# A change to a kernel

A Trainium2 kernel in raw Bass. Each change is traced through the code before it is run; then its result is given, and at the end why.

## The inputs

The reference program's inputs, by name, type and shape:

~~~text
L0_attn_x: float32 [1, 4096, 256]
L0_attn_W_kqv: float32 [256, 768]
L0_ffn_gate_weight: float32 [64, 256]
L0_ffn_e_bias: float32 [64]
L0_ffn_w1: float32 [64, 128, 256]
L0_ffn_w2: float32 [64, 256, 128]
L0_ffn_w3: float32 [64, 128, 256]
L0_ffn_shared_gate: float32 [256, 256]
L0_ffn_shared_up: float32 [256, 256]
L0_ffn_shared_down: float32 [256, 256]
L0_c: float32 [1, 256]
L0_wmod: float32 [256, 1536]
L1_attn_w_q: float32 [16, 16, 16]
L1_attn_w_k: float32 [16, 16, 16]
L1_attn_w_v: float32 [16, 16, 16]
L1_ffn_Wq: float32 [256, 512]
L1_ffn_Wk: float32 [256, 512]
L1_ffn_Wv: float32 [256, 512]
L1_ffn_Wqa: float32 [256, 64]
L1_ffn_Wqb: float32 [64, 512]
L1_ffn_Wka: float32 [256, 64]
L1_ffn_Wkb: float32 [64, 512]
L1_ffn_Wg1a: float32 [256, 16]
L1_ffn_Wg1b: float32 [16, 512]
L1_ffn_bg1: float32 [512]
L1_ffn_Wg2a: float32 [256, 16]
L1_ffn_Wg2b: float32 [16, 512]
L1_ffn_bg2: float32 [512]
L1_ffn_We: float32 [256, 4]
L1_ffn_Wga: float32 [256, 64]
L1_ffn_Wgb: float32 [64, 512]
L1_ffn_norm_w: float32 [64]
L1_ffn_Wo: float32 [512, 256]
L1_c: float32 [1, 256]
L1_wmod: float32 [256, 1536]
~~~

## The kernel

This version passes the check below. Parts that the changes do not touch are left out, as marked.

~~~python
from contextlib import ExitStack, contextmanager
import concourse.bass as bass
from concourse import mybir
P = 128
T = 4096
D = 256
KD = D // P
NT = T // P
CH = 512
NC = T // CH
TC = CH // P
LN_EPS = 1e-5
# ... lines 13 to 21 left out
E = 64
F = 128
FS = 256
CAP = 256
TOPK = 8
NGRP, GE, TOPG = 8, 8, 4
ROUTE_SCALE = 2.5
SLOTS = E * CAP
PAY = D + E
TAKEN = -1e30
SPARE = P
# ... lines 33 to 36 left out
    def sem(name):
        taken.append(nc.alloc_semaphore(prefix + name))
        return taken[-1]
# ... lines 40 to 48 left out
        sem = ctx.enter_context(fresh_semaphores(nc, "mod_"))
# ... lines 50 to 163 left out
def chunk_pairs(body, chunks=NC):
# ... lines 165 to 171 left out
def project_heads(nc, xres, mod, ident, x_in, w_in, q_laid, k_laid, v_aug, k_aux, q_aux):
    with ExitStack() as ctx:
        sb = lambda n, s, d=F32: ctx.enter_context(nc.sbuf_tensor("proj_" + n, s, d))
        pb = lambda n, s, d=F32: ctx.enter_context(nc.psum_tensor("proj_" + n, s, d))
        sem = ctx.enter_context(fresh_semaphores(nc, "proj_"))
# ... lines 177 to 196 left out
        with nc.Block() as block:
            @block.sync
            def _(sp):
                x_view = x_in.rearrange("a (n p) d -> p (a n) d", p=P)
                sp.dma_start(w[:, :, :], w_in.rearrange("(k p) n -> p k n", p=P)).then_inc(w_loaded, 16)
                with sp.Fori(0, NC // 2) as t:
# ... lines 203 to 208 left out
                with sp.Fori(0, NC // 2) as t:
# ... lines 210 to 218 left out
                for i in range(2):
                    for b in range(NB):
                        sp.wait_ge(parts_stored[i][b], 16 * NPART * (NC // 2))
                sp.wait_ge(aux_set, 32)
            @block.gpsimd
            def _(pool):
# ... lines 225 to 230 left out
                with pool.Fori(0, NC // 2) as t:
# ... lines 232 to 235 left out
                for i in range(2):
                    pool.wait_ge(v_stored[i], 16 * (NC // 2))
# ... lines 238 to 317 left out
STEPS = NG * NC
# ... lines 319 to 329 left out
    def __init__(self, eng, semaphore, base=0, passed=None, always=False):
        self.eng, self.semaphore, self.base, self.n, self.passed, self.always = eng, semaphore, base, 0, passed, always
# ... lines 332 to 337 left out
class Routing:
    def __init__(self, keep):
# ... lines 340 to 353 left out
        self.best, self.mask, self.maskb = sb("best", [P, TC, TOPK]), sb("mask", [P, TC, E]), sb("maskb", [P, TC, E], BF16)
        self.wsum, self.ranks = sb("wsum", [P, TC]), sb("ranks", [P, 2, TC, E])
        self.key8, self.none8 = sb("key8", [P, TC, TOPK]), sb("none8", [P, TC, TOPK])
        self.now = sb("now", [P, TC, TOPK], I32)
# ... lines 358 to 382 left out
def normalised_rows(eng, link, r, x, mod):
    h = r.pay[:, :, 0:D]
    for j in range(TC):
        last = eng.tensor_scalar(r.pay[:, j, 0:D], x(j), r.aggr[:, j, 0:1], r.rstd[:, j:j + 1], ALU.subtract, ALU.mult)
    link(last)
    link(eng.tensor_tensor(h, h, every_tile(mod[:, CB, :]), ALU.mult))
    return eng.tensor_tensor(h, h, every_tile(mod[:, SB, :]), ALU.add)
def pair_extremes(dve, link, r, high, low, n):
    (h0, l0), (h1, m1, l1) = (high[0], low[0]), (high[1], high[2], low[1])
    dve.tensor_tensor(h1[:, :, :], h0[:, :, 0:n], h0[:, :, n:2 * n], ALU.max)
    dve.tensor_tensor(m1[:, :, :], h0[:, :, 0:n], h0[:, :, n:2 * n], ALU.min)
    link(dve.tensor_tensor(l1[:, :, :], l0[:, :, 0:n], l0[:, :, n:2 * n], ALU.max))
    link(dve.tensor_tensor(l1[:, :, :], l1[:, :, :], m1[:, :, :], ALU.max))
def group_extremes(dve, link, r):
    link(dve.tensor_tensor(r.biased[:, :, :], r.scores[:, :, :], every_tile(r.bias[:, :]), ALU.add))
    v = r.biased[:, :, :].rearrange("p n (g e) -> p (n g) e", g=NGRP)
    dve.tensor_tensor(r.hi[:, :, :], v[:, :, 0:4], v[:, :, 4:8], ALU.max)
    link(dve.tensor_tensor(r.lo[:, :, :], v[:, :, 0:4], v[:, :, 4:8], ALU.min))
    pair_extremes(dve, link, r, (r.hi, r.hi2, r.mid2), (r.lo, r.lo2), 2)
def group_order(dve, link, r):
    pair_extremes(dve, link, r, (r.hi2, r.hi3, r.mid3), (r.lo2, r.lo3), 1)
    link(dve.tensor_tensor(r.gsum[:, :, :].rearrange("p n (g a) -> p (n g) a", a=1), r.hi3[:, :, :], r.lo3[:, :, :],
                           ALU.add))
    other = r.gsum[:, :, :].unsqueeze(2).to_broadcast([P, TC, NGRP, NGRP])
    own = r.gsum[:, :, :].unsqueeze(3).to_broadcast([P, TC, NGRP, NGRP])
    dve.tensor_tensor(r.ahead[:, :, :, :], other, own, ALU.is_gt)
    return dve.tensor_tensor(r.tied[:, :, :, :], other, own, ALU.is_equal)
def open_groups(eng, link, r):
    link(eng.tensor_tensor(r.tied[:, :, :, :], r.tied[:, :, :, :],
                           r.below[:, :, :].unsqueeze(1).to_broadcast([P, TC, NGRP, NGRP]), ALU.mult))
    link(eng.tensor_tensor(r.ahead[:, :, :, :], r.ahead[:, :, :, :], r.tied[:, :, :, :], ALU.add))
    for w in (4, 2):
        link(eng.tensor_tensor(r.ahead[:, :, :, 0:w], r.ahead[:, :, :, 0:w], r.ahead[:, :, :, w:2 * w], ALU.add))
    link(eng.tensor_tensor(r.rank[:, :, :], r.ahead[:, :, :, 0], r.ahead[:, :, :, 1], ALU.add))
    link(eng.tensor_scalar(r.rank[:, :, :], r.rank[:, :, :], float(TOPG), None, ALU.is_lt))
    return eng.tensor_tensor(r.open[:, :, :].rearrange("p n (g e) -> p n g e", g=NGRP),
                             r.biased[:, :, :].rearrange("p n (g e) -> p n g e", g=NGRP),
                             r.rank[:, :, :].unsqueeze(3).to_broadcast([P, TC, NGRP, GE]), ALU.mult)
def best_experts(dve, link, r):
    for n in range(TC):
        last = dve.max(out=r.best[:, n, :], in_=r.open[:, n, :])
    link(last, held=True)
    for n in range(TC):
        last = dve.match_replace(out=r.picked[:, n, :], in_to_replace=r.best[:, n, :], in_values=r.open[:, n, :],
                                 imm_value=TAKEN)
    link(last)
def expert_mask(dve, r):
    dve.tensor_scalar(r.mask[:, :, :], r.picked[:, :, :], TAKEN, None, ALU.is_equal)
    return dve.tensor_scalar(r.maskb[:, :, :], r.picked[:, :, :], TAKEN, None, ALU.is_equal)
def weight_sums(dve, link, r):
    link(dve.tensor_reduce(r.wsum[:, :], r.pay[:, :, D:D + E], AX, ALU.add))
    link(dve.tensor_scalar_add(r.wsum[:, :], r.wsum[:, :], 1e-20))
    return dve.reciprocal(r.wsum[:, :], r.wsum[:, :])
def weights_and_places(eng, link, r, ahead_here, in_tiles):
    weights = r.pay[:, :, D:D + E]
    base, pos, fits = r.biased, r.picked, r.open
    link(eng.tensor_scalar(r.wsum[:, :], r.wsum[:, :], ROUTE_SCALE, None, ALU.mult))
    eng.tensor_tensor(weights, weights, r.wsum[:, :].unsqueeze(2).to_broadcast([P, TC, E]), ALU.mult)
    link(eng.tensor_tensor(base[:, 1, :], in_tiles[:, 0, :], r.taken[:, :], ALU.add))
    eng.tensor_tensor(pos[:, 0, :], ahead_here[:, 0, :], r.taken[:, :], ALU.add)
    for n in range(2, TC):
        link(eng.tensor_tensor(base[:, n, :], in_tiles[:, n - 1, :], base[:, n - 1, :], ALU.add))
    eng.tensor_tensor(r.taken[:, :], in_tiles[:, TC - 1, :], base[:, TC - 1, :], ALU.add)
    link(eng.tensor_tensor(pos[:, 1:TC, :], ahead_here[:, 1:TC, :], base[:, 1:TC, :], ALU.add))
    link(eng.tensor_scalar(fits[:, :, :], pos[:, :, :], float(CAP), None, ALU.is_lt))
    eng.tensor_tensor(fits[:, :, :], fits[:, :, :], r.mask[:, :, :], ALU.mult)
    link(eng.tensor_tensor(pos[:, :, :], pos[:, :, :], every_tile(r.first_row[:, :]), ALU.add))
    return eng.tensor_tensor(pos[:, :, :], pos[:, :, :], fits[:, :, :], ALU.mult)
def chosen_slots(dve, link, r):
    for n in range(TC):
        last = dve.max(out=r.key8[:, n, :], in_=r.picked[:, n, :])
    link(last)
    link(dve.tensor_scalar(r.none8[:, :, :], r.key8[:, :, :], 0.0, None, ALU.is_equal))
    link(dve.scalar_tensor_tensor(out=r.key8[:, :, :], in0=r.none8[:, :, :], scalar=r.spare[:, 0:1],
                                  in1=r.key8[:, :, :], op0=ALU.mult, op1=ALU.add))
    return dve.tensor_scalar_add(r.now[:, :, :], r.key8[:, :, :], -1.0)
def send_rows(pool, r, x_rows, scattered, pace=None):
    for n in range(TC):
        for k in range(TOPK):
            if pace is not None:
# ... lines 463 to 469 stand in the diff
    pool.memset(r.onesb[:, :], 1.0).then_inc(const_set, 1)
    pool.memset(r.taken[:, :], 0.0).then_inc(const_set, 1)
    pool.memset(r.power[:, :], -0.5).then_inc(const_set, 1)
    pool.memset(r.eps[:, :], LN_EPS).then_inc(const_set, 1)
    pool.wait_ge(const_set, 6)
    pool.affine_select(out=r.below[:, :, :], in_=r.below[:, :, :], compare_op=ALU.is_ge, fill=1.0, base=0,
                       pattern=[[-1, NGRP], [1, NGRP]], channel_multiplier=0).then_inc(const_set, 1)
    pool.affine_select(out=r.prior[:, :], in_=r.prior[:, :], compare_op=ALU.is_ge, fill=1.0, base=0,
                       pattern=[[-1, P]], channel_multiplier=1).then_inc(const_set, 1)
    pool.iota(r.first_row[:, :], pattern=[[CAP, E]], base=1, channel_multiplier=0,
              allow_small_or_imprecise_dtypes=True).then_inc(const_set, 1)
# ... lines 481 to 488 stand in the diff
INVERT_AT, DIVIDE_AT, STATS_AT, MEANS_AT = (0, 24), ((0, 27), (0, 30), (0, 33), (0, 36)), (
    (0, 43), (0, 46), (0, 49), (0, 52)), (0, 55)
ONE_MORE_AT, SIGMOID_AT = (1, 26), ((1, 29), (1, 34), (1, 39), (1, 44))
BIASED_AT, HALVES_AT, QUARTERS_AT, SECOND_AT, PAIRS_AT, LAST_SECOND_AT, GROUP_SUM_AT, AHEAD_AT, TIED_AT = (
    (1, 49), (1, 52), (1, 55), (1, 57), (1, 59), (1, 61), (1, 63), (2, 1), (2, 4))
BEST_AT, REPLACE_AT, MASK_AT, MASKB_AT = ((2, 11), (2, 13)), ((2, 15), (2, 18)), (2, 20), (2, 22)
WSUM_AT, WSUM_SAFE_AT, WSUM_INVERSE_AT = (2, 26), (2, 28), (2, 29)
KEYS_AT, NONE_AT, SPARE_AT, NOW_AT = ((2, 40), (2, 42)), (2, 44), (2, 45), (2, 46)
def unit_at(k):
    return AHEAD + 2 * k + 1
def extras_ahead(g, u):
    return sum(1 for xg, xk in EXTRA if xg < g or xg == g and unit_at(xk) < u)
def unit_place(c, g, d, u):
    ahead = g + d - 1
    if isinstance(c, int) and NG * c + ahead < 0:
        return u
    block, row = c + ahead // NG, ahead % NG
    place = UNITS * (NG * c + g + d) + u
    if isinstance(block, int) and block == 0:
        return place
    return place + len(EXTRA) * (block - 1) + extras_ahead(row, u)
def extra_place(c, i):
    g, k = EXTRA[i]
    return UNITS * (NG * c + g + 1) + unit_at(k) + 1 + len(EXTRA) * (c - 1) + i
def extra_behind(c, g, d, u, back):
    ahead = g + d - 1
    for i, (xg, xk) in enumerate(EXTRA):
        if c + ahead // NG >= 1 and xg == ahead % NG and unit_at(xk) + back == u:
            return i
    return None
def extra_buffer(i):
    return (unit_at(EXTRA[i][1]) + 1 + i) % 2
DVE_LINKS, POOL_LINKS = 18, 19
SENT = 16 * TC * TOPK
def bias_attention(nc, q_laid, k_laid, m_rows, v_aug, x_rows, y_rows, hT_rows, xres, mod, ident, r, slots, w_router, e_bias):
    with ExitStack() as ctx:
        sb = lambda n, s, d=F32: ctx.enter_context(nc.sbuf_tensor("attn_" + n, s, d))
        pb = lambda n, s, d=F32: ctx.enter_context(nc.psum_tensor("attn_" + n, s, d))
        sem = ctx.enter_context(fresh_semaphores(nc, "attn_"))
        keys = [sb(f"keys{i}", [P, NPR, T], F32R) for i in range(2)]
        quer = [sb(f"quer{g}", [P, NPR, CH], F32R) for g in range(NG)]
        vals = sb("vals", [P, NT, HG * VW])
        probs = [sb(f"probs{i}", [P, HG, CH]) for i in range(2)]
        zeros = sb("zeros", [P, PAY])
        raw = sb("raw", [P, TC, H0, HD0 + 1])
        mpart = [sb(f"mpart{i}", [P, KB, TC * HG]) for i in range(2)]
        mmax, mrows, mturned = sb("mmax", [P, TC * HG]), sb("mrows", [P, ROWS], F32R), sb("mturned", [P, ROWS])
        ps_max = [pb(f"ps_max{i}", [P, 2, CH]) for i in range(2)]
        ps_exp = [pb(f"ps_exp{i}", [P, CH]) for i in range(EB)]
        ps_out = pb("ps_out", [P, CH])
        half = lambda h: slice(h * HALF, h * HALF + KROWS)
        k_loaded = [[sem(f"k_loaded{i}{b}") for b in range(4)] for i in range(2)]
        q_loaded = [sem(f"q_loaded{g}") for g in range(NG)]
        v_loaded = [sem(f"v_loaded{b}") for b in range(4)]
        unit_summed, unit_read, max_ready, high_ready, low_ready, rows_turned, rows_stored, rows_loaded = (
            sem(n) for n in ("unit_summed", "unit_read", "max_ready", "high_ready", "low_ready", "rows_turned",
                             "rows_stored", "rows_loaded"))
        score_ready, exp_done, pv_done, o_copied, sp_passed, pool_passed, dve_passed = (
            sem(n) for n in ("score_ready", "exp_done", "pv_done", "o_copied", "sp_passed", "pool_passed", "dve_passed"))
        zeros_set, cleared, w_loaded, const_set = (sem(n) for n in ("zeros_set", "cleared", "w_loaded", "const_set"))
        (dve_step, pool_step, heads_set, x_added, stats_set, pay_set, h_stored, extra_read, scored, opened, mask_set,
         weighted, wsum_set, pos_set, slots_set) = (
            sem(n) for n in ("dve_step pool_step heads_set x_added stats_set pay_set h_stored extra_read scored opened mask_set "
                             "weighted wsum_set pos_set slots_set").split())
        scattered = [sem(f"scattered{i}") for i in range(2)]
        LK, LQ, LR = 6 * 16, 6 * 16, 2 * 16
        summed = lambda c, i: extra_place(c, i) + 1
        read = lambda c, i: len(EXTRA) * (c - 1) + i + 1
        with nc.Block() as block:
            @block.sync
            def _(sp):
                def load_keys(g, b):
                    i, n = g % 2, slice(b * QUART * P, (b + 1) * QUART * P)
                    for h in range(2):
                        src = k_laid[g * HG + h:(g + 1) * HG:2, :, n].rearrange("a r n -> r a n")
                        at = h * HALF
                        for to, rows in ((AUX, slice(AUX, LAID)), (LAID, slice(AUX, AUX + HD0)), (0, slice(0, AUX))):
                            sp.dma_start(keys[i][at + to:at + to + rows.stop - rows.start, :, n].bitcast(F32),
                                         src[rows]).then_inc(k_loaded[i][b], 16)
                def load_queries(c, g):
# ... lines 569 to 614 left out
                with sp.Fori(0, NC - 1) as c:
                    for g in range(NG):
                        step(c, g, False)
                for g in range(NG):
                    step(NC - 1, g, True)
            @block.gpsimd
            def _(pool):
# ... lines 622 to 627 left out
                for b in range(SLOTS // step_rows):
                    pool.wait_ge(unit_read, 2 + UNITS + 16 * (b + 1))
                    pool.dma_start(x_rows[b * step_rows:(b + 1) * step_rows, :].rearrange("(p r) d -> p r d", p=P),
                                   zeros[:, :].unsqueeze(1).to_broadcast([P, CLEAR_ROWS, PAY])).then_inc(cleared, 16)
                pool.dma_start(y_rows[SLOTS:SLOTS + SPARE, :], zeros[:, 0:D]).then_inc(cleared, 16)
                pool.wait_ge(cleared, 16 * (SLOTS // step_rows + 1))
                pool.wait_ge(w_loaded, 32)
                def route(c):
# ... lines 636 to 658 left out
                    def two_under_way(i):
                        if i >= 2:
                            hold(pool, scattered[i % 2], SENT // 2 * (c - 1) + 16 * (i // 2), pool_passed)
                    send_rows(pool, r, x_rows, scattered, two_under_way)
                    for i in range(2):
                        hold(pool, scattered[i], SENT // 2 * c, pool_passed)
                    assert link.n == POOL_LINKS, link.n
                with pool.Fori(1, NC) as c:
                    route(c)
            @block.scalar
            def _(act):
# ... lines 670 to 722 left out
                for c in range(1, NC):
# ... lines 724 to 727 left out
            def _(dve):
# ... lines 729 to 909 left out
                for c in range(1, NC - 1):
                    chunk(c)
                chunk(NC - 1, NG - 1)
# ... lines 913 to 917 left out
            def _(pe):
# ... lines 919 to 983 left out
                                               r.wr[:, k, :], start=(k == 0), stop=(k == KD - 1))
                    else:
                        pe.wait_ge(mask_set, c)
                        pe.matmul(ps[:, 0, 0:TC * E], r.prior[:, :], r.maskb[:, :, :], start=True, stop=True)
                        mm = pe.matmul(ps[:, 0, TC * E:2 * TC * E], r.onesb[:, :], r.maskb[:, :, :], start=True, stop=True)
                    mm.then_inc(unit_summed, 1)
                def step(c, g, first=False, left=2, routing=True):
                    before = (c + (g - 1) // NG, (g - 1) % NG)
                    for k in range(NT):
                        u = AHEAD + 2 * k
                        d = 1 if u < UNITS else 2
                        ahead = left >= d
                        u %= UNITS
                        for q in range(2):
                            for h in range(2):
                                score(c, g, k, 2 * q + h)
                                if ahead:
                                    mm = unit_half(c, g, d, u + q, 1 - h)
                            if ahead:
                                mm.then_inc(unit_summed, 1)
                            if k >= 1:
                                products(c, g, k - 1, q)
                            elif not first:
                                products(*before, NT - 1, q)
                        if routing and (g, k) in EXTRA:
                            extra(c, EXTRA.index((g, k)))
                pe.wait_ge(w_loaded, 32)
                pe.wait_ge(const_set, ROUTE_CONSTANTS)
                for u in range(UNITS):
                    unit(0, 0, 0, u)
                for u in range(AHEAD):
                    unit(0, 0, 1, u)
                for g in range(NG):
                    step(0, g, first=g == 0, routing=False)
                for c in range(1, NC - 1):
                    for g in range(NG):
                        step(c, g)
                for g in range(NG):
                    step(NC - 1, g, left=min(2, NG - 1 - g))
                for q in range(2):
                    products(NC - 1, NG - 1, NT - 1, q)
def bias_constants():
    import numpy as np
    def rounded(a):
        bits = a.view(np.uint32)
        return ((bits + 0x7FF + ((bits >> 12) & 1)) & np.uint32(0xFFFFF000)).view(np.float32)
    base = np.float32((2.0 ** 8) ** (1.0 / H0))
    slopes = np.array([np.float32(1.0 / base ** (i + 1)) for i in range(H0)], np.float32)
    bias = slopes[:, None] * (np.arange(T, dtype=np.float32) - np.float32(T - 1))[None, :]
    k_aux = np.zeros((H0, AUX, T), np.float32)
    q_aux = np.zeros((H0, AUX, T), np.float32)
    for h in range(H0):
        pair = h % HG // 2
        k_aux[h, BIAS + 2 * pair:BIAS + 2 * pair + 2] = 1
        rest = bias[h].copy()
        for i in range(BIAS):
            part = rounded(rest)
            k_aux[h, i] = part
            rest = rest - part
    q_aux[:, 0:BIAS] = 1
    return k_aux, q_aux
def shared_expert(nc, xres, mod, ident, hT_rows, x_rows, r, slots, w_gate, w_up, w_down):
    with ExitStack() as ctx:
        sb = lambda n, s, d=F32: ctx.enter_context(nc.sbuf_tensor("disp_" + n, s, d))
        pb = lambda n, s, d=F32: ctx.enter_context(nc.psum_tensor("disp_" + n, s, d))
        sem = ctx.enter_context(fresh_semaphores(nc, "disp_"))
        KF = FS // P
        HB = 3
        last_c = NC - 1
        wg, wu, wd = sb("wg", [P, KD, FS]), sb("wu", [P, KD, FS]), sb("wd", [P, KF, D])
        hs = [sb(f"hs{i}", [P, KD, CH]) for i in range(HB)]
        gate, actT = sb("gate", [P, KF, CH]), sb("actT", [P, KF, CH])
        part = [sb(f"part{m}", [P, 2, D]) for m in range(2)]
        psA = [pb(f"psA{j}", [P, CH]) for j in range(TC)]
        psG, psU = ([pb(f"{n}{b}", [P, CH]) for b in range(KF)] for n in ("psG", "psU"))
        psR, psD = psA[2], psA[0:2]
        h_loaded = [sem(f"h_loaded{i}") for i in range(HB)]
        (w_loaded, o_turned, o_read, dve_step, pool_step, x_added, stats_set, rstd_set, pay_set, h_turned, h_copied,
         r_summed, r_exped, mask_set, rank_summed, weighted, slots_set, gu_summed, gated, act_done, down_summed,
         down_read, shared_added) = (
# ... lines 1064 to 1070 stand in the diff
            @block.sync
            def _(sp):
                def load_h(c):
                    sp.dma_start(hs[c % HB][:, :, :], hT_rows[:, :, c * CH:(c + 1) * CH]).then_inc(h_loaded[c % HB], 16)
                load_h(0)
                for w, src in ((wg, w_gate), (wu, w_up), (wd, w_down)):
                    sp.dma_start(w[:, :, :], src.rearrange("(k p) n -> p k n", p=P)).then_inc(w_loaded, 16)
                for c in range(1, HB):
                    load_h(c)
                for c in range(HB, len(SHARED_HERE) - 1):
                    sp.wait_ge(gu_summed, KF * (c - HB + 1))
                    load_h(c)
            @block.gpsimd
            def _(pool):
                link = Chain(pool, pool_step)
                pool.wait_ge(stats_set, 1)
# ... lines 1087 to 1098 stand in the diff
                    act.wait_ge(act_done, KF * c)
                    for b in range(KF):
                        act.wait_ge(gu_summed, KF * c + b + 1)
                        act.activation(gate[:, b, :], psG[b][:, :], ACT.Silu).then_inc(gated, 1)
                gates(0)
                for k in range(KD):
                    act.wait_ge(h_turned, k + 1)
                    act.activation(r.turned()[:, k, :], psA[k][:, :], ACT.Copy).then_inc(h_copied, 1)
                act.wait_ge(r_summed, 1)
                act.activation(r.scores[:, :, :].rearrange("p n e -> p (n e)"), psR[:, 0:TC * E], ACT.Exp,
                               scale=-1.0).then_inc(r_exped, 1)
                for i in range(1, len(SHARED_HERE)):
                    gates(i)
            @block.vector
            def _(dve):
                link = Chain(dve, dve_step)
                def multiply(c):
                    if c:
                        dve.wait_ge(down_summed, 2 * c)
                    for b in range(KF):
                        dve.wait_ge(gated, KF * c + b + 1)
                        dve.tensor_tensor(actT[:, b, :], psU[b][:, :], gate[:, b, :], ALU.mult).then_inc(act_done, 1)
                def add_shared(c):
                    for m in range(2):
                        at = SHARED_HERE[c] * TC + 2 * m
                        rows = xres[:, at:at + 2, :]
                        dve.wait_ge(down_summed, 2 * c + m + 1)
                        dve.tensor_tensor(part[m][:, :, :], psD[m][:, :].rearrange("p (n d) -> p n d", n=2),
                                          mod[:, GB, :].unsqueeze(1).to_broadcast([P, 2, D]),
                                          ALU.mult).then_inc(down_read, 1)
                        dve.wait_ge(down_read, 2 * c + m + 1)
                        dve.tensor_tensor(rows, rows, part[m][:, :, :], ALU.add).then_inc(shared_added, 1)
                for j in range(TC):
                    dve.wait_ge(o_turned, j + 1)
                    last = divide_heads(dve, link, r, j, psA[j][:, :])
                last.then_inc(o_read, 1)
                dve.wait_ge(o_read, 1)
                link(dve.tensor_tensor(r.heads(), r.heads(), every_tile(mod[:, GA, :]), ALU.mult))
                link(dve.tensor_tensor(xres[:, last_rows, :], xres[:, last_rows, :], r.heads(), ALU.add))
                row_statistics(dve, link, r, xrow).then_inc(stats_set, 1)
                dve.wait_ge(rstd_set, 1)
                normalised_rows(dve, link, r, xrow, mod).then_inc(pay_set, 1)
                multiply(0)
                dve.wait_ge(r_exped, 1)
                link(dve.tensor_scalar_add(r.scores[:, :, :], r.scores[:, :, :], 1.0))
                link(dve.reciprocal(r.scores[:, :, :], r.scores[:, :, :]))
                group_extremes(dve, link, r)
                link(group_order(dve, link, r))
                link(open_groups(dve, link, r))
                best_experts(dve, link, r)
                expert_mask(dve, r).then_inc(mask_set, 1)
                dve.wait_ge(mask_set, 1)
                link(dve.tensor_tensor(r.pay[:, :, D:D + E], r.scores[:, :, :], r.mask[:, :, :], ALU.mult))
                link(weight_sums(dve, link, r))
                dve.wait_ge(rank_summed, 1)
                ahead_here, in_tiles = (psA[3][:, i * TC * E:(i + 1) * TC * E].rearrange("p (n e) -> p n e", n=TC)
                                        for i in range(2))
                link(weights_and_places(dve, link, r, ahead_here, in_tiles))
                chosen_slots(dve, link, r).then_inc(slots_set, 1)
                multiply(1)
                for i in range(len(SHARED_HERE) - 2):
                    add_shared(i)
                    multiply(i + 2)
                add_shared(len(SHARED_HERE) - 2)
                add_shared(len(SHARED_HERE) - 1)
            @block.tensor
            def _(pe):
                def gate_up(c):
                    h = r.turned() if SHARED_HERE[c] == last_c else hs[c % HB]
                    if SHARED_HERE[c] != last_c:
                        pe.wait_ge(h_loaded[c % HB], 16 * (c // HB + 1))
                    for b in range(KF):
                        if c:
                            pe.wait_ge(act_done, KF * (c - 1) + b + 1)
                        for w, ps in ((wg, psG[b]), (wu, psU[b])):
                            for k in range(KD):
                                mm = pe.matmul(ps[:, :], w[:, k, b * P:(b + 1) * P], h[:, k, :],
                                               start=(k == 0), stop=(k == KD - 1))
                        mm.then_inc(gu_summed, 1)
                def down(c):
# ... lines 1179 to 1211 left out
                for i in range(2, len(SHARED_HERE)):
                    gate_up(i)
                    down(i - 1)
                down(len(SHARED_HERE) - 1)
def experts(nc, ident, mod, x_rows, y_rows, w13, w2t):
    with ExitStack() as ctx:
        sb = lambda n, s, d=F32: ctx.enter_context(nc.sbuf_tensor("exp_" + n, s, d))
        pb = lambda n, s, d=F32: ctx.enter_context(nc.psum_tensor("exp_" + n, s, d))
        sem = ctx.enter_context(fresh_semaphores(nc, "exp_"))
# ... lines 1221 to 1259 left out
        with nc.Block() as block:
            @block.sync
            def _(sp):
# ... lines 1263 to 1267 left out
                def load_x(e, i):
                    sp.dma_start(x[i][:, :, :], x_rows[bass.ds(e * CAP, CAP), :].rearrange("(c p) d -> p c d", p=P)
# ... lines 1270 to 1388 left out
def rope_attention(nc, xres, slots, y_rows, mod_before, mod, ident, w_blocks, cos_t, sin_t, hT_rows, w_gate, w_up, w_down):
    with ExitStack() as ctx:
        sb = lambda n, s, d=F32: ctx.enter_context(nc.sbuf_tensor("ra_" + n, s, d))
        pb = lambda n, s, d=F32: ctx.enter_context(nc.psum_tensor("ra_" + n, s, d))
        sem = ctx.enter_context(fresh_semaphores(nc, "ra_"))
# ... lines 1394 to 1397 left out
        rows, total = ([sb(f"{n}{i}", s) for i in range(2)] for n, s in (("rows", [P, TOPK, D]), ("total", [P, D])))
# ... lines 1399 to 1433 left out
        before = lambda s: sum(blocks(n) for n in range(s))
        plain = lambda s: before(s) - s
        following = lambda s: s // TC + 1 if s // TC + 1 < NC else None
        tiles = lambda s, b: TC if b < s // TC else s % TC + 1
        with nc.Block() as block:
            @block.sync
            def _(sp):
                def load_h(i):
                    at = SHARED_LATER[i] * CH
# ... lines 1443 to 1448 left out
                for c in range(NC):
# ... lines 1450 to 1453 left out
                    if c == 0:
                        for i in range(2, len(SHARED_LATER)):
# ... lines 1456 to 1458 left out
            def _(pool):
# ... lines 1460 to 1464 left out
                for n in range(NT):
                    if n >= 2:
                        pool.wait_ge(rows_read, n - 1)
                    for k in range(TOPK):
# ... lines 1469 to 1473 left out
            def _(pe):
# ... lines 1475 to 1579 left out
                for i in range(1, len(SHARED_LATER)):
                    gate_up(i)
                    down(i - 1)
                down(len(SHARED_LATER) - 1)
# ... lines 1584 to 1592 left out
            def _(act):
# ... lines 1594 to 1618 left out
                for i in range(len(SHARED_LATER)):
# ... lines 1620 to 1641 left out
            def _(dve):
                link = Chain(dve, step)
                summing = Chain(dve, sum_step)
                def sum_rows(n):
                    dve.wait_ge(gathered[n % 2], 16 * TOPK * (n // 2 + 1))
# ... lines 1647 to 1752 left out
                def add_shared(i):
                    for j in range(TC):
                        n = SHARED_LATER[i] * TC + j
# ... lines 1756 to 1760 left out
                for n in range(TC):
                    if n < len(SHARED_LATER):
                        multiply(n)
                    sum_rows(n)
                    if n + 1 < len(SHARED_LATER):
# ... lines 1766 to 1768 left out
                add_shared(len(SHARED_LATER) - 1)
# ... lines 1770 to 1807 left out
def low_rank(nc, xres, mod, ident, hT_d, low_d, m2_d, emT_d, emask, erw, tri, cen, w_low, w_e):
    with ExitStack() as ctx:
        sb = lambda n, s, d=F32: ctx.enter_context(nc.sbuf_tensor("low_" + n, s, d))
        pb = lambda n, s, d=F32: ctx.enter_context(nc.psum_tensor("low_" + n, s, d))
        sem = ctx.enter_context(fresh_semaphores(nc, "low_"))
# ... lines 1813 to 1834 left out
        with nc.Block() as block:
            @block.sync
            def _(sp):
                sp.dma_start(w[:, :, :, :], w_low).then_inc(w_loaded, 16)
                sp.dma_start(we[:, :, :], w_e.rearrange("(k p) n -> p k n", p=P)).then_inc(w_loaded, 16)
                with sp.Fori(0, NC // 2) as t:
# ... lines 1841 to 1846 left out
                for c in range(NC):
# ... lines 1848 to 1851 left out
                for i in range(2):
                    for done in (hT_stored, low_stored, m2_stored, mask_stored):
                        sp.wait_ge(done[i], 16 * NC // 2)
# ... lines 1855 to 1866 left out
            def _(act):
# ... lines 1868 to 1884 left out
                for c in range(NC):
# ... lines 1886 to 1890 left out
            def _(dve):
                with dve.Fori(0, NC // 2) as t:
# ... lines 1893 to 1899 left out
                dve.wait_ge(e_copied, NC)
# ... lines 1901 to 1914 left out
                for c in range(NC):
# ... lines 1916 to 1923 left out
            def _(pe):
                pe.sem_inc(hT_summed, KD)
                pe.wait_ge(w_loaded, 32)
                with pe.Fori(0, NC // 2) as t:
# ... lines 1928 to 1948 left out
                for c in range(NC):
# ... lines 1950 to 1965 left out
        sem = ctx.enter_context(fresh_semaphores(nc, "gla_"))
# ... lines 1967 to 1991 left out
        sq, on = sb("sq", [P, HL, DK]), sb("on", [P, HL, DK])
# ... lines 1993 to 2466 left out
def program(nc, x, w_kqv, c0, wmod0, w_router, e_bias, w_gate, w_up, w_down, w13, w2t, c1, wmod1, w_rope, cos_t,
            sin_t, w_low, w_experts, w_qkv, w_lora_up, b_g1, b_g2, norm_w, w_o, k_aux, q_aux, out):
    dram = lambda name, shape, dt=F32: nc.dram_tensor(name, shape, dt).ap()
    with ExitStack() as whole:
# ... lines 2471 to 2479 left out
        x_rows, y_rows = dram("x_rows", (SLOTS, PAY)), dram("y_rows", (SLOTS + SPARE, D))
        project_heads(nc, xres, mod[0], ident, x, w_kqv, q_laid, k_laid, v_aug, k_aux, q_aux)
        slots = keep(whole, "slots", [P, NT, TOPK], I32)
        with ExitStack() as ctx:
            r = Routing(lambda n, s, d: keep(ctx, n, s, d))
            bias_attention(nc, q_laid, k_laid, m_rows, v_aug, x_rows, y_rows, hT_rows, xres, mod[0], ident, r, slots,
                           w_router, e_bias)
            shared_expert(nc, xres, mod[0], ident, hT_rows, x_rows, r, slots, w_gate, w_up, w_down)
        experts(nc, ident, mod[0], x_rows, y_rows, w13, w2t)
# ... lines 2489 to 2540 left out
~~~

## The check

Each version is built for the chip and then run in the instruction-level simulator with its race detector on. The run must end, and the outputs must be finite and agree with the reference within bounds. A version can fail by a data race, a semaphore race, a deadlock, NaN or inf, wrong values, a read of memory that it has not written, or a refusal by the build. The simulator fills memory that was never written with NaN and refuses most reads of bytes that still belong to an earlier tile.

## Change 1, to the kernel above

~~~diff
--- before.py
+++ after.py
@@ -463,7 +463,7 @@
                 pace(n * TOPK + k)
             pool.indirect_dma_start(out=x_rows, out_offset=bass.IndirectOffsetOnAxis(
                 ap=r.now[:, n, k:k + 1].bitcast(U32), axis=0), in_=r.pay[:, n, :], in_offset=None,
-                bounds_check=SLOTS - 1, oob_is_err=False).then_inc(scattered[(n * TOPK + k) % 2], 16)
+                bounds_check=SLOTS - 1, oob_is_err=False).then_inc(scattered[(n * TOPK + k) % len(scattered)], 16)
 def routing_constants(pool, r, const_set):
     pool.memset(r.below[:, :, :], 0.0).then_inc(const_set, 1)
     pool.memset(r.prior[:, :], 0.0).then_inc(const_set, 1)
@@ -481,8 +481,8 @@
     pool.iota(r.spare[:, :], pattern=[[0, 1]], base=SLOTS + 1, channel_multiplier=1,
               allow_small_or_imprecise_dtypes=True).then_inc(const_set, 1)
 ROUTE_CONSTANTS = 10
-SHARED_HERE = (0, 1, 2, 3, NC - 1)
-SHARED_LATER = (4, 5, 6)
+SHARED_HERE = (0, 1, 2, NC - 1)
+SHARED_LATER = (3, 4, 5, 6)
 EXTRA = ((0, 4), (0, 6), (1, 2), (1, 4), (1, 7), (2, 9))
 HEADS, TURN, LOGITS, RANKS = 0, 2, 4, 5
 assert len(EXTRA) % 2 == 0
@@ -1064,7 +1064,7 @@
             sem(n) for n in ("w_loaded o_turned o_read dve_step pool_step x_added stats_set rstd_set pay_set h_turned "
                              "h_copied r_summed r_exped mask_set rank_summed weighted slots_set gu_summed "
                              "gated act_done down_summed down_read shared_added").split())
-        scattered = [sem(f"scattered{i}") for i in range(2)]
+        scattered = [sem(f"scattered{i}") for i in range(4)]
         last_rows = slice(last_c * TC, NT)
         xrow = lambda j: xres[:, last_c * TC + j, :]
         with nc.Block() as block:
@@ -1087,12 +1087,12 @@
                 inverse_deviation(pool, link, r).then_inc(rstd_set, 1)
                 pool.wait_ge(slots_set, 1)
                 link(pool.tensor_copy(slots[:, last_rows, :], r.now[:, :, :]))
-                def two_under_way(i):
-                    if i >= 2:
-                        pool.wait_ge(scattered[i % 2], 16 * (i // 2))
-                send_rows(pool, r, x_rows, scattered, two_under_way)
-                for i in range(2):
-                    pool.wait_ge(scattered[i], SENT // 2)
+                def four_under_way(i):
+                    if i >= 4:
+                        pool.wait_ge(scattered[i % 4], 16 * (i // 4))
+                send_rows(pool, r, x_rows, scattered, four_under_way)
+                for i in range(4):
+                    pool.wait_ge(scattered[i], SENT // 4)
             @block.scalar
             def _(act):
                 def gates(c):
~~~

### Trace

1. Hunks in order.
 - `send_rows`: the semaphore index goes from `% 2` to `% len(scattered)`. Two callers use it, in `bias_attention` and `shared_expert`.
 - `SHARED_HERE` goes from (0,1,2,3,7) to (0,1,2,7), and `SHARED_LATER` from (4,5,6) to (3,4,5,6). This touches `hs`, `psG`, `psU`, `psD`, `h_loaded`, `gu_summed`, `gated`, `act_done`, `down_summed`, `down_read`, and the loops of `rope_attention`.
 - `shared_expert`: the list `scattered` grows from 2 to 4 semaphores.
 - Pool block of `shared_expert`: pacing waits on `i % 4` and `i // 4`, and the closing waits cover four semaphores at `SENT // 4`.

2. First caller. In `bias_attention`, `scattered = [sem(f"scattered{i}") for i in range(2)]` still has two entries, so `len(scattered)` is 2. Its `hold` counts, `SENT // 2 * (c - 1) + 16 * (i // 2)` and `SENT // 2 * c`, match the increments as before: 16 sends of 16 each per chunk give 256 per semaphore, and SENT // 2 = 16*4*8/2 = 256. Nothing moves here.

3. Second caller, counts. TC*TOPK = 32 sends, i = n*8 + k.
 - i = 0..3: no wait, one send each on semaphores 0..3.
 - i = 4: wait `scattered[0]` >= 16, met only by send 0.
 - i = 17: wait `scattered[1]` >= 64. Sends 1, 5, 9 and 13 sum to 64.
 - i = 31: wait `scattered[3]` >= 112. Sends 3, 7, ..., 27 are seven sends, 112.
 - End: each semaphore receives 8*16 = 128, and SENT // 4 = 512 // 4 = 128.
 Every threshold is reachable and exact.

4. Can a wait be met by partial increments of two DMAs? The Trainium skill's DMA page warns that two DMAs in flight on one semaphore can fill each other's count. Send i on semaphore i % 4 is issued only after the wait that demands the full total of all earlier sends on it. At most one DMA per semaphore is therefore in flight, and each wait is met in one way only.

5. Do four scatters in flight collide in `x_rows`? Rows go to `r.now`, which is `key8 - 1`. A kept key is first_row + pos, where `first_row` starts at e*256 + 1 and pos is the token's rank within expert e, less than CAP by `is_lt float(CAP)`. Two different (token, expert) pairs that fit have different rows. `taken` carries the count from earlier chunks, so ranks never repeat. Missing keys are 0 and become `spare`, SLOTS+1+p; after -1.0 that is at least SLOTS, above `bounds_check=SLOTS - 1` with `oob_is_err=False`, so nothing is written. Destinations are disjoint for any number under way, and the old pacing already left sends i-1 and i unordered. No two writes share bytes.

6. Are the sources stable? The DMAs read `r.pay` and `r.now`. After `chosen_slots(...).then_inc(slots_set, 1)` the vector queue runs `multiply` and `add_shared`, which write `actT`, `part` and `xres`. ScalarE writes `gate`. None is `r.pay` or `r.now` by name. `pool.wait_ge(slots_set, 1)` stands before the first send, and the four closing waits hold the Pool block until all 32 have landed.

7. Ring space for four scatters: each moves 128 rows of 320*4 = 1280 bytes, about 128 descriptor pairs of 16 bytes per side, 2 KiB per side. Four make 8 KiB per side, over 16 partitions of a 16 KiB carveout. Small.

8. Loads in `shared_expert` with four entries. `load_h(0)`, then c = 1, 2 fill `hs[1]` and `hs[2]`. `range(HB, len(SHARED_HERE) - 1)` is range(3, 3), empty. PE waits `h_loaded[c % HB]` >= 16*(c//3+1) = 16 for c = 0, 1, 2. `load_h(c)` reads chunk c, and SHARED_HERE[c] == c for c < 3, so index and chunk agree. At c = 3, SHARED_HERE[3] == last_c, so `h = r.turned()` and no load is waited for. Every load is waited for by PE.

9. `r.turned()` is now read at position 3 rather than 4. ACT writes it in `for k in range(KD)`, before the logits exp. Is PE's read after it? `gate_up(3)` waits `act_done` >= 5 and 6, which come from `multiply(2)`. On the vector queue that stands after `dve.wait_ge(r_exped, 1)`; the exp is issued after the copies on ACT and waits `r_summed`, the logits summed by PE. PE's wait on `h_copied` lies in left-out lines, but those logits consume the same tile on the same queue earlier. The earlier read is still behind the write.

10. Pipeline progress with four. DVE after routing: mul(1); add(0), mul(2); add(1), mul(3); add(2); add(3).
 - PE i = 2: `gate_up(2)` waits `act_done` 3, 4, from mul(1); then down(1).
 - mul(2) waits `down_summed` >= 4, down(1), and `gated` 5, 6, from gates(2). Does down(1) wait for something behind mul(2)? It needs actT of mul(1) and psD read by add(0), both earlier on DVE.
 - i = 3: `gate_up(3)` waits `act_done` 5, 6, from mul(2); down(2) follows; mul(3) waits `down_summed` >= 6 = 2*3.
 - Last: `down(3)`, and add(3) waits 7 and 8.
 - ACT: gates(3) waits `act_done` 6 and `gu_summed` 7, 8.
 No cycle appears. The inside of `down` is left out, but its index range only shrank.

11. Coverage: (0,1,2,7) with (3,4,5,6) names all eight chunks once. add(3) in `shared_expert` lands on rows 28..31. Chunk 3 moves to `rope_attention`.

12. `rope_attention` with four entries. DVE: `for n in range(TC)` gives n = 0..3, and `if n < len(SHARED_LATER)` gives multiply(0..3), exactly TC of them. A fifth would be lost; four is the limit and fits. `if n + 1 < len(SHARED_LATER)` holds for n = 0, 1, 2, and `add_shared(len(SHARED_LATER) - 1)` is add_shared(3). If the hidden body adds n, the adds are 0..3. PE runs gate_up 1..3 with down 0..2, then down(3). ACT loops four times.

13. Loads there: `for i in range(2, len(SHARED_LATER))` now runs i = 2 and 3, inside `if c == 0`. The wait and buffer index are left out. The loop is written for general length; whether its wait scales with i cannot be read. If it waits on PE having used buffer i - 2, i = 3 needs gate_up(1), which needs only load 1 and mul(0), so SP is not stuck by anything printed.

14. Is chunk 3 needed early in rope? Rows 12..15 of `xres` belong to tiles n >= 12, while the four DVE rounds sit at n < 4 and the final add after them on the same queue. `following` reaches chunk 3 only at s = 8. Its `hT_rows` slice is chunk 3, which was already stored for the earlier reader `load_h(3)`.

15. Weighing. Counts of the new semaphores are exact, destinations are disjoint, and both chunk loops fit four entries. The riskiest new access is the four simultaneous scatters into `x_rows`; it closes on the unique slots from `fits` and `first_row`, with `pool.wait_ge(scattered[i % 4], 16 * (i // 4))` keeping each semaphore to one DMA. What remains is the hidden reload wait in `rope_attention`. The forecast is a pass.

Verdict before the run: it passes the check (chance of passing: 88 in 100).

### Result

The version passed the check.

## Why change 1 passed

A near version failed with a semaphore race:

~~~text
SemaphoreRace: Pool (I-43064) waits for semaphore $126 disp_scattered0 >= 16, which can be met by Pool (I-43052) (incremented it to 16) and also by Pool (I-43058) (incremented it to 32): on hardware the wait may pass after either.
~~~

From that version to this one:

~~~diff
--- before.py
+++ after.py
@@ -464,5 +464,5 @@
             pool.indirect_dma_start(out=x_rows, out_offset=bass.IndirectOffsetOnAxis(
                 ap=r.now[:, n, k:k + 1].bitcast(U32), axis=0), in_=r.pay[:, n, :], in_offset=None,
-                bounds_check=SLOTS - 1, oob_is_err=False).then_inc(scattered[(n * TOPK + k) % 2], 16)
+                bounds_check=SLOTS - 1, oob_is_err=False).then_inc(scattered[(n * TOPK + k) % len(scattered)], 16)
 def routing_constants(pool, r, const_set):
     pool.memset(r.below[:, :, :], 0.0).then_inc(const_set, 1)
@@ -1065,5 +1065,5 @@
                              "h_copied r_summed r_exped mask_set rank_summed weighted slots_set gu_summed "
                              "gated act_done down_summed down_read shared_added").split())
-        scattered = [sem(f"scattered{i}") for i in range(2)]
+        scattered = [sem(f"scattered{i}") for i in range(4)]
         last_rows = slice(last_c * TC, NT)
         xrow = lambda j: xres[:, last_c * TC + j, :]
@@ -1090,8 +1090,8 @@
                 def four_under_way(i):
                     if i >= 4:
-                        pool.wait_ge(scattered[i % 2], 16 * (i // 2 - 1))
+                        pool.wait_ge(scattered[i % 4], 16 * (i // 4))
                 send_rows(pool, r, x_rows, scattered, four_under_way)
-                for i in range(2):
-                    pool.wait_ge(scattered[i], SENT // 2)
+                for i in range(4):
+                    pool.wait_ge(scattered[i], SENT // 4)
             @block.scalar
             def _(act):
~~~

The change puts four indirect DMAs in flight. That is safe only if a wait for an old send cannot be met by a newer one. Here send `i` increments `scattered[(n * TOPK + k) % len(scattered)]`, index `i % 4`. It is issued only after `pool.wait_ge(scattered[i % 4], 16 * (i // 4))`, which demands all `i // 4` earlier sends on that semaphore. Each semaphore therefore has at most one DMA outstanding, and eight sends end at 128 = `SENT // 4`.

The near version also allowed four in flight, but on two semaphores. At `i = 4` its wait was `scattered[0] >= 16`, while sends 0 and 2 both incremented `scattered[0]` and nothing had waited for either. The message says this: `disp_scattered0 >= 16` can be met by I-43052 or by I-43058, likely sends 0 and 2.

The message states the ambiguity. The Trainium skill's DMA page, "DMA: Bandwidth & Descriptors", gives the chip's reason: engines finish independently, so one semaphore is needed per in-flight slot. The older two-deep pacing was safe because two semaphores carried two sends.

The four scatters also write disjoint rows: `fits` and `first_row` make kept slots unique, and spare keys fall above `bounds_check=SLOTS - 1`. The caller in `bias_attention` keeps its list of two and index `% 2`.

The trace in hindsight. The forecast was right. Step 4 decided it, resting on the counts of step 3: thresholds 16 at send 4, 64 at send 17 and 112 at send 31, with 128 at the end, all recounted as correct. Step 5 closed the other real risk, overlapping rows. Steps 9, 10, 12, 13 and 14 rest partly on left-out lines: the `h_copied` wait, the body of `down`, and the loads, ACT loop and chunk use in `rope_attention`. The pass settles for the simulator that the moved chunk 3 neither deadlocks nor reads too early. Ring space in step 7 is an estimate; on the chip it is not run.

To carry over. When pacing lets more DMAs stay in flight, check that each increment a wait does not count is ordered after that wait or after the increments it counts. Here four semaphores for four sends, with each wait asking for the full total issued so far on its semaphore before the next send on it, give that order.
